# A change to a kernel

A Trainium2 kernel in raw Bass. Each change is traced through the code before it is run; then its result is given, and at the end why.

## The inputs

The reference program's inputs, by name, type and shape:

~~~text
x: float32 [4, 512, 256]
cond_64: float32 [4, 64]
fside_16xSxS_0: float32 [16, 512, 512]
mask_BxS_bk0: bool [4, 512]
L0_cond_wt: float32 [8, 256]
L0_cond_wg: float32 [8, 64]
L0_cond_w_gate: float32 [8, 256, 128]
L0_cond_w_up: float32 [8, 256, 128]
L0_cond_w_down: float32 [8, 128, 256]
L0_cond_sw_gate: float32 [256, 256]
L0_cond_sw_up: float32 [256, 256]
L0_cond_sw_down: float32 [256, 256]
L1_cond_g_in: float32 [256]
L1_cond_null_attn_bias: float32 [16]
L1_cond_Wq: float32 [256, 1024]
L1_cond_Wkv: float32 [256, 128]
L1_cond_Wo: float32 [1024, 256]
L1_cond_g_out: float32 [256]
~~~

## The kernel

This version passes the check below. Parts that the changes do not touch are left out, as marked.

~~~python
from contextlib import ExitStack
import concourse.bass as bass
from concourse import mybir
P = 128
F32 = mybir.dt.float32
F32R = mybir.dt.float32r
BF16 = mybir.dt.bfloat16
U8 = mybir.dt.uint8
I32 = mybir.dt.int32
ALU = mybir.AluOpType
ACT = mybir.ActivationFunctionType
AX_X = mybir.AxisListType.X
AX_XY = mybir.AxisListType.XY
BIG = 1e30
EPS = 1e-5
LEAK = 0.01
CREDIT = 2
def moe_then_attention(nc, x, cond, fside, mask, wt, wg, w_gate, w_up, w_down, sw_gate, sw_up, sw_down,
                       g_in, null_bias, w_q, w_kv, w_o, g_out, out):
    NB, S, H = x.shape
    E = w_gate.shape[0]
    M = w_gate.shape[2]
    NSH = sw_gate.shape[1] // M
    NU = NSH + E
    G = cond.shape[1]
    NH = fside.shape[0]
    INNER = w_q.shape[1]
    DH = INNER // NH
# ... lines 29 to 40 stand in the diff
        def sem(name):
            return ctx.enter_context(nc.semaphore(name))
# ... lines 43 to 48 stand in the diff
        xtl = sb("xtl", [P, KB, NB * S], F32R)
        wraw = sb("wraw", [P, NU * 3 * 256])
        wqh = sb("wqh", [P, KB, INNER], F32R)
        wql = sb("wql", [P, KB, INNER], F32R)
        wkvh = sb("wkvh", [P, KB, 3 * DH], F32R)
# ... lines 54 to 58 left out
        obuf = sb("obuf", [P, QT, H])
        ident = sb("ident", [P, P])
        identb = sb("identb", [P, P], BF16)
        small = hid[0:8, 1, :]
        wtT = sb("wtT", [P, KB, 8])
# ... lines 64 to 69 stand in the diff
        nbias = sb("nbias", [P, NH])
        gin = sb("gin", [P, KB])
        gout = sb("gout", [P, H])
        oc = sb("oc", [P, H])
        masku = obuf[0:1, 2:4, :].rearrange("p t h -> p (t h)").bitcast(U8)
        maskb = sb("maskb", [1, NB * S], BF16)
        onesb = sb("onesb", [1, P], BF16)
        live4 = sb("live4", [1, QT])
        pow2 = sb("pow2", [1, QT])
        livew = sb("livew", [1, 1])
        livei = sb("livei", [1, 1], I32)
# ... lines 81 to 84 left out
        w3 = sb("w3", [P, NT, 3, E], BF16)
        w3t = sb("w3t", [3 * E, NT * P], BF16)
# ... lines 87 to 97 left out
        with ExitStack() as early:
            wh = early.enter_context(nc.sbuf_tensor("wh", [P, NU, 3, 256], F32R))
            wl = early.enter_context(nc.sbuf_tensor("wl", [P, NU, 3, 256], F32R))
        qt_sb = sb("qt_sb", [P, PAIRS, NB, P])
# ... lines 102 to 107 left out
        yt = xtf[:, 0, :, :]
        xn = xtf[:, 1, :, :].rearrange("p k (t h) -> p (k t) h", h=H)
        wraw_u = wraw[:, :].rearrange("p (u w n) -> p u w n", u=NU, w=3)
# ... lines 111 to 121 stand in the diff
        wq_in = sem("wq_in")
        wo_in = sem("wo_in")
        vec_in = sem("vec_in")
        mask_in = sem("mask_in")
# ... lines 126 to 129 left out
        xt_tr = sem("xt_tr")
        xt_ev = sem("xt_ev")
        xt_high = sem("xt_high")
        xt_low = sem("xt_low")
        routed = sem("routed")
        dve_chain = sem("dve_chain")
        pool_chain = sem("pool_chain")
        w3_ready = sem("w3_ready")
        w3_tr = sem("w3_tr")
        w3_ev = sem("w3_ev")
        wh_done = sem("wh_done")
        wl_done = sem("wl_done")
        wqh_done = sem("wqh_done")
        wql_done = sem("wql_done")
        live_done = sem("live_done")
        g_ready = sem("g_ready")
        g_free = sem("g_free")
        u_ready = sem("u_ready")
        u_free = sem("u_free")
        wb_ready = sem("wb_ready")
        wb_free = sem("wb_free")
# ... lines 151 to 153 left out
        down_done = sem("down_done")
        y_free = sem("y_free")
        m_ready = sem("m_ready")
        m_free = sem("m_free")
# ... lines 158 to 168 left out
        xnl_done = sem("xnl_done")
        ob_ready = sem("ob_ready")
        ob_out = sem("ob_out")
        tiles_set = sem("tiles_set")
        q_ready = sem("q_ready")
        q_evac = sem("q_evac")
# ... lines 175 to 182 left out
        v_evac = sem("v_evac")
        s_ready = sem("s_ready")
        s_added = sem("s_added")
# ... lines 186 to 209 left out
        row_out = sem("row_out")
# ... lines 211 to 216 stand in the diff
                  ob_out)
        def wait_apart(eng, semaphore, value):
            eng.wait_ge(semaphore, value)
            eng.sem_inc(passed, 1)
        def split3(mm, acc, wa, wb_, ra, rb, first, last):
            mm(acc, wa, ra, start=first, stop=False)
            mm(acc, wa, rb, start=False, stop=False)
            return mm(acc, wb_, ra, start=False, stop=last)
        @block.sync
# ... lines 226 to 247 stand in the diff
            sp.dma_start(wq_raw, w_q.rearrange("(k p) n -> p k n", p=P)).then_inc(wq_in, 16)
            kvr = w_kv.rearrange("(k p) n -> p k n", p=P)
# ... lines 250 to 280 stand in the diff
                n[0] += 1
                ins.then_inc(pool_chain, 1)
                pool.wait_ge(pool_chain, n[0])
# ... lines 284 to 308 left out
            def after(b):
                wait_apart(pool, mv_done, (b + 1) * QT)
                pool.tensor_scalar(rstd[:, :], mv[:, :, 1], EPS, None, ALU.add).then_inc(ln_eps, 1)
                pool.wait_ge(ln_eps, b + 1)
                pool.tensor_tensor(rstd[:, :], rstd[:, :], half[:, :], ALU.pow).then_inc(rstd_done, 1)
                pool.wait_ge(oc_done, 1)
# ... lines 315 to 322 stand in the diff
            pool.wait_ge(down_done, CREDIT + TOT)
            pool.memset(kz[:, :, :, :], 0.0).then_inc(tiles_set, 1)
            pool.memset(v1[:, :, DH:D1], 1.0).then_inc(tiles_set, 1)
# ... lines 326 to 348 stand in the diff
                            for b in range(NB):
# ... lines 350 to 362 left out
                    for b in range(NB):
                        wait_apart(pool, ln_mv, t * NB + b + 1)
                        pool.tensor_scalar(rstd[:, b:b + 1], mv[:, b, 1:2], EPS, None, ALU.add).then_inc(ln_eps, 1)
# ... lines 366 to 372 stand in the diff
            act.dma_start(small[:, H:H + G], wg).then_inc(small_in, 16)
            act.dma_start(small[0:NB, H + P:H + P + G], cond).then_inc(small_in, 16)
            act.dma_start(small[0:NB, H + P + G:H + P + 2 * G], cond).then_inc(small_in, 16)
# ... lines 376 to 380 left out
            act.dma_start(nv1[:, 0:DH], cond[1].partition_broadcast(P)).then_inc(vec_in, 16)
            act.sem_inc(g_free, CREDIT)
            act.sem_inc(y_free, CREDIT)
# ... lines 384 to 403 stand in the diff
                act.wait_ge(down_done, n + 1)
                act.activation(huh[:, s % 2, :], hid[:, s % 2, :], ACT.Copy).then_inc(huh_done, 1)
            def xn_evac(b, k):
# ... lines 407 to 449 stand in the diff
                            act.wait_ge(tiles_set, 2)
                            act.activation(kz[0:DH, :, 0, :], proj_ps[0][0:DH, :].rearrange("p (b t) -> p b t", b=NB),
                                           ACT.Copy).then_inc(kv_evac, 1)
# ... lines 453 to 477 left out
                    for b in range(NB):
                        for i in range(2):
                            act.wait_ge(ot_ready, t * (2 * NB) + 2 * b + i + 1)
# ... lines 481 to 487 stand in the diff
            def link(ins):
                chain[0] += 1
                ins.then_inc(dve_chain, 1)
                dve.wait_ge(dve_chain, chain[0])
# ... lines 492 to 500 left out
            link(dve.tensor_copy(nvc[:, :], condT[:, 1:2].to_broadcast([P, P])))
            link(dve.memset(nkz[:, :], 0.0))
# ... lines 503 to 523 stand in the diff
            dve.wait_ge(consts, 3)
# ... lines 525 to 540 left out
            link(dve.tensor_copy(w3[:, :, 0, :], e_[:, :, :]))
            link(dve.tensor_tensor(c_[:, :, :], e_[:, :, :], w3[:, :, 0, :], ALU.subtract))
# ... lines 543 to 559 stand in the diff
                    .then_inc(hul_done, 1)
# ... lines 561 to 573 left out
            def add_moe(b, i):
                dve.wait_ge(m_ready, b * 4 + 1 + i)
                rows = xtok[:, bass.ds(b * QT + 2 * i, 2), :]
                dve.tensor_tensor(rows, rows, misc_ps[:, :].rearrange("p (t h) -> p t h", t=2), ALU.add)\
                    .then_inc(m_free, 1)
            def stats(b):
                wait_apart(dve, m_free, OC_M + b * 4 + 2)
                for t in range(QT):
                    dve.bn_stats(st6[:, t, :], xtok[:, bass.ds(b * QT + t, 1), :]
                                 .rearrange("p a h -> p (a h)")).then_inc(st_done, 1)
                wait_apart(dve, st_done, (b + 1) * QT)
                for t in range(QT):
                    dve.bn_aggr(mv[:, t, :], st6[:, t, :]).then_inc(mv_done, 1)
            def normalise(b):
                dve.wait_ge(rstd_done, b + 1)
                for t in range(QT):
                    dve.tensor_scalar(xn[:, t, :], xtok[:, bass.ds(b * QT + t, 1), :].rearrange("p a h -> p (a h)"),
                                      mv[:, t, 0:1], rstd[:, t:t + 1], ALU.subtract, ALU.mult).then_inc(xn_done, 1)
            def split_xn(b, k):
                dve.wait_ge(m_free, OC_M + b * 4 + 3 + k)
                dst = xth[:, k, bass.ds(b * S, S)]
                dve.tensor_copy(dst, yt[:, k, :]).then_inc(xnh_done, 1)
                dve.wait_ge(xnh_done, b * 2 + k + 1)
                dve.tensor_tensor(xtl[:, k, bass.ds(b * S, S)], yt[:, k, :], dst.bitcast(F32), ALU.subtract)\
                    .then_inc(xnl_done, 1)
            def experts(b, first):
                for s in range(NU):
# ... lines 601 to 606 stand in the diff
                    dve.wait_ge(leaked, n + 1)
                    if s >= NSH:
                        r = b * E + s - NSH
                        dve.wait_ge(wb_ready, r + 1)
                        dve.tensor_tensor(hid[:, s % 2, :], hid[:, s % 2, :], wb_ps[:, :], ALU.mult)\
                            .then_inc(wb_free, 1)
                        dve.wait_ge(wb_free, r + 2)
# ... lines 614 to 619 stand in the diff
                        if s in (2, 3):
                            add_moe(b - 1, s - 2)
                        if s == 4:
                            stats(b - 1)
                        if s == 5:
# ... lines 625 to 653 stand in the diff
                                for g in range(NG):
                                    dve.wait_ge(pv_ready, j * NW + b * NG + g + 1)
# ... lines 656 to 662 left out
                            for b in range(NB):
                                for g in range(NG):
                                    dve.wait_ge(s_ready, j * NW + b * NG + g + 1)
                                    if g == 0:
                                        if b >= 2:
                                            dve.wait_ge(pt_ready, 1 + j * NW + (b - 1) * NG)
                                        else:
                                            dve.wait_ge(pt_ready, 1 + j * NW)
# ... lines 671 to 677 stand in the diff
                                dve.wait_ge(s_max, j * NB + b + 1)
# ... lines 679 to 709 left out
                    for b in range(NB):
                        n = t * NB + b
                        acc = pv_ps[b % 2][:, 0:H]
# ... lines 713 to 715 left out
                        dve.bn_aggr(mv[:, b, :], st6[:, b, :]).then_inc(ln_mv, 1)
# ... lines 717 to 731 stand in the diff
            tr = nc.tensor.transpose
            pe.sem_inc(down_done, CREDIT)
            pe.wait_ge(consts, 2)
            pe.wait_ge(small_in, 64)
            for k in range(KB):
# ... lines 737 to 770 stand in the diff
                if s == 0:
                    pe.wait_ge(y_free, CREDIT + b * KB)
                for k in range(KB):
                    cols = slice(k * P, (k + 1) * P)
                    ins = split3(mm, y_ps[k][:, :], wh[:, s, 2, cols], wl[:, s, 2, cols],
                                 huh[:, s % 2, :], hul[:, s % 2, :], s == 0, s == NU - 1)
                ins.then_inc(down_done, 1)
# ... lines 778 to 783 left out
            def moe_rows(b, i):
                pe.wait_ge(y_free, CREDIT + (b + 1) * KB)
                pe.wait_ge(m_free, OC_M + b * 4 + i)
                for t in range(2):
                    for k in range(KB):
                        ins = tr(misc_ps[:, t * H + k * P:t * H + (k + 1) * P],
                                 yt[:, k, (2 * i + t) * P:(2 * i + t + 1) * P], ident[:, :])
                ins.then_inc(m_ready, 1)
            def xn_cols(b, k):
                pe.wait_ge(xn_done, (b + 1) * QT)
                pe.wait_ge(m_free, OC_M + b * 4 + 2 + k)
                for t in range(QT):
                    ins = tr(misc_ps[:, t * P:(t + 1) * P], xn[:, t, k * P:(k + 1) * P], ident[:, :])
                ins.then_inc(m_ready, 1)
            def experts(b, first):
                for s in range(NU):
                    n = b * NU + s
                    def product(acc, kind):
                        for k in range(KB):
                            cols = slice(k * M, (k + 1) * M)
                            ins = split3(mm, acc, wh[:, s, kind, cols], wl[:, s, kind, cols],
# ... lines 805 to 811 stand in the diff
                        wait_apart(pe, wb_free, b * E + s - NSH + 1)
                        mm(wb_ps[:, :], sel[:, s - NSH, :], w3t[:, bass.ds(b * S, S)], start=True, stop=True)\
                            .then_inc(wb_ready, 1)
                    pe.wait_ge(u_free, n + 1)
# ... lines 816 to 821 stand in the diff
                        if s in (2, 3):
# ... lines 823 to 870 stand in the diff
                                          lambda kk: wkvl[:, kk, 0:2 * DH], k)
                            ins.then_inc(kv_ready, 1)
                            wait_apart(pe, kv_evac, j * 3 + 3)
                            for b in range(NB):
                                ins = tr(proj_ps[0][:, b * DH:(b + 1) * DH], vt[:, b, :], ident[0:DH, 0:DH])
# ... lines 876 to 883 stand in the diff
                                for i in range(2):
                                    ins = mm(acc[:, i * 2 * P:(i + 1) * 2 * P], qt_sb[:, 2 * g + i, b, :],
# ... lines 886 to 904 left out
                            def weighted(b):
# ... lines 906 to 909 left out
                                values(b, NG - 1)
                            pe.wait_ge(ln_norm, 1 + t * NB)
# ... lines 912 to 919 stand in the diff
                            pe.reg_add(jobs, jobs, 1)
                    j = pe.snap(jobs, min_val=0, max_val=QT * QT)
# ... lines 922 to 933 left out
                    def out_project(b):
                        n = t * NB + b
                        pe.wait_ge(ot_evac, 2 * (n + 1))
                        if b >= 2:
                            pe.wait_ge(ln_norm, 1 + n - 1)
                        for jj in range(PAIRS):
# ... lines 940 to 950 stand in the diff
# ... lines 951 to 966 left out
~~~

## The check

Each version is built for the chip and then run in the instruction-level simulator with its race detector on. The run must end, and the outputs must be finite and agree with the reference within bounds. A version can fail by a data race, a semaphore race, a deadlock, NaN or inf, wrong values, a read of memory that it has not written, or a refusal by the build. The simulator fills memory that was never written with NaN and refuses most reads of bytes that still belong to an earlier tile.

## Change 1, to the kernel above

~~~diff
--- before.py
+++ after.py
@@ -29,12 +29,13 @@
     KB = H // P
     QT = S // P
     NT = NB * QT
+    NC = QT
     PAIRS = NH // 2
     HG = 4
     NG = NH // HG
     D1 = DH + 1
     NW = NB * NG
-    assert M == P and S == 512 and KB == 2 and DH == 64 and NB == 4 and NSH == 2 and NU % 2 == 0 and G == DH
+    assert M == P and S == 512 and KB == 2 and DH == 64 and NB == QT == 4 and NSH == 2 and NU % 2 == 0 and G == DH
     with ExitStack() as ctx:
         def sb(name, shape, dt=F32):
             return ctx.enter_context(nc.sbuf_tensor(name, shape, dt))
@@ -43,6 +44,7 @@
         bank = [ctx.enter_context(nc.psum_tensor(f"bank{i}", [P, 512], F32)) for i in range(8)]
         gate_ps, up_ps, wb_ps, y_ps, misc_ps = bank[0:2], bank[2:4], bank[4], bank[5:7], bank[7]
         logit_ps, pt_ps, pv_ps, proj_ps = bank[0:2], bank[2:4], bank[5:7], (bank[4], bank[7])
+        s_ps = (*logit_ps, *proj_ps)
         xtok = sb("xtok", [P, NT, H])
         xtf = sb("xtf", [P, 2, KB, S])
         xth = sb("xth", [P, KB, NB * S], F32R)
@@ -64,6 +66,7 @@
         wgT = sb("wgT", [G, 8])
         condT = sb("condT", [P, 4])
         gcol = hid[0:G, 0, :].rearrange("p (b t) -> p b t", b=NB)
+        glog = sb("glog", [P, NB, E])
         nkz = sb("nkz", [P, 2])
         nvc = sb("nvc", [P, P])
         nv1 = sb("nv1", [P, D1])
@@ -111,11 +114,9 @@
         bias = wraw[:, 0:NH * P].rearrange("p (h k) -> p h k", h=NH)
         wq_raw = wraw[:, NH * P:NH * P + KB * INNER].rearrange("p (k n) -> p k n", k=KB)
         wkv_raw = wraw[:, NH * P + KB * INNER:NH * P + KB * INNER + KB * 3 * DH].rearrange("p (k n) -> p k n", k=KB)
-        xth_q = xth[:, :, :].rearrange("p k (b s) -> p k b s", b=NB)
-        xtl_q = xtl[:, :, :].rearrange("p k (b s) -> p k b s", b=NB)
-        xtok_q = xtok[:, :, :].rearrange("p (b t) h -> p b t h", b=NB)
         mask_q = maskb[:, :].rearrange("o (b s) -> o b s", b=NB)
-        out_q = out.rearrange("b (t p) h -> b p t h", p=P)
+        out_t = out.rearrange("b (t p) h -> t p b h", p=P)
+        x_t = x.rearrange("b (t p) h -> t p b h", p=P)
         x_in = [sem(f"x_in{b}") for b in range(NB)]
         small_in = sem("small_in")
         w_in = [sem(f"w_in{i}") for i in range(1 + E // 2)]
@@ -211,6 +212,10 @@
         passed = sem("passed")
         block = ctx.enter_context(nc.Block())
         UNIT_IN = [0] * NSH + [1 + e // 2 for e in range(E)]
+        def tile_of(c):
+            return (c + QT - 1) & (QT - 1)
+        def chunk_of(tile):
+            return (tile + 1) & (QT - 1)
         OC_M = 2
         TOT = NB * NU
         primed = (s_added, pt_ready, wo_ready, alpha_done, o_added, on_done, ln_norm, v_evac, pt_evac, row_out,
@@ -226,22 +231,19 @@
         def _(sp):
             for semaphore in primed:
                 sp.sem_inc(semaphore, 1)
-            sp.dma_start(xtok[:, 0:QT, :], x[0].rearrange("(t p) h -> p t h", p=P)).then_inc(x_in[0], 16)
+            for c in range(NC):
+                sp.dma_start(xtok[:, c * NB:(c + 1) * NB, :], x_t[tile_of(c)]).then_inc(x_in[c], 16)
             for kind, src in ((0, sw_gate), (1, sw_up)):
                 for u in range(NSH):
                     sp.dma_start(wraw_u[:, u, kind, :].rearrange("p (k m) -> p k m", k=KB),
                                  src.rearrange("(k p) (u m) -> u p k m", p=P, u=NSH)[u]).then_inc(w_in[0], 16)
             sp.dma_start(wraw_u[:, 0:NSH, 2, :], sw_down.rearrange("(u p) h -> p u h", p=P)).then_inc(w_in[0], 16)
-            sp.dma_start(xtok[:, QT:2 * QT, :], x[1].rearrange("(t p) h -> p t h", p=P)).then_inc(x_in[1], 16)
             for i in range(E // 2):
                 for e in (2 * i, 2 * i + 1):
                     for kind, src in ((0, w_gate), (1, w_up)):
                         sp.dma_start(wraw_u[:, NSH + e, kind, :].rearrange("p (k m) -> p k m", k=KB),
                                      src[e].rearrange("(k p) m -> p k m", p=P)).then_inc(w_in[1 + i], 16)
                     sp.dma_start(wraw_u[:, NSH + e, 2, :], w_down[e]).then_inc(w_in[1 + i], 16)
-                if i < 2:
-                    sp.dma_start(xtok[:, (2 + i) * QT:(3 + i) * QT, :],
-                                 x[2 + i].rearrange("(t p) h -> p t h", p=P)).then_inc(x_in[2 + i], 16)
             sp.dma_start(wo[:, :, :], w_o.rearrange("(j p) h -> p j h", p=P)).then_inc(wo_in, 16)
             sp.wait_ge(wh_done, NU)
             sp.wait_ge(wl_done, NU)
@@ -250,31 +252,28 @@
             sp.dma_start(wkv_raw[:, :, 0:DH], kvr[:, :, DH:2 * DH]).then_inc(wq_in, 16)
             sp.dma_start(wkv_raw[:, :, DH:2 * DH], kvr[:, :, 0:DH]).then_inc(wq_in, 16)
             sp.dma_start(wkv_raw[:, :, 2 * DH:3 * DH], kvr[:, :, 0:DH]).then_inc(wq_in, 16)
-            with sp.Fori(0, NB) as b:
-                sp.wait_ge(ob_ready, b + 1)
-                sp.dma_start(out_q[b], obuf[:, :, :]).then_inc(ob_out, 16)
-            sp.wait_ge(ob_out, 1 + 16 * NB)
             sp.wait_ge(live_done, 1)
             live = sp.value_load(livei[0:1, 0:1], min_val=0, max_val=2 ** QT - 1)
             jobs = sp.alloc_register("sp_jobs")
-            tiles = sp.alloc_register("sp_tiles")
             sp.reg_mov(jobs, 0)
-            sp.reg_mov(tiles, 0)
-            with sp.Fori(0, QT) as q:
+            with sp.Fori(0, QT) as t:
+                q = (QT - 1) - t
                 with sp.If((live & ((2 << q) - 1)) > 0):
-                    with sp.Fori(0, q + 1) as k:
+                    with sp.Fori(0, q + 1) as back:
+                        k = (q - back).with_bounds(min_val=0, max_val=QT - 1)
                         with sp.If(((live >> k) & 1) > 0):
                             j = sp.snap(jobs, min_val=0, max_val=QT * QT)
                             sp.wait_ge(s_added, 1 + j * NW)
                             sp.dma_start(bias, fside[:, bass.ds(q * P, P), bass.ds(k * P, P)]
                                          .rearrange("h p k -> p h k")).then_inc(bias_in, 16)
                             sp.reg_add(jobs, jobs, 1)
-                    t = sp.snap(tiles, min_val=0, max_val=QT)
+                    sp.wait_ge(ob_out, 1 + 16 * NC)
                     for b in range(NB):
                         sp.wait_ge(row_done, t * NB + b + 1)
-                        sp.dma_start(out_q[b][:, bass.ds(q, 1), :], obuf[:, b:b + 1, :]).then_inc(row_out, 16)
+                        sp.dma_start(out_t[bass.ds(q, 1), :, b, :].rearrange("a p h -> p a h"),
+                                     obuf[:, b:b + 1, :]).then_inc(row_out, 16)
                     wait_apart(sp, row_out, 1 + t * (16 * NB) + 16 * NB)
-                    sp.reg_add(tiles, tiles, 1)
+            sp.wait_ge(ob_out, 1 + 16 * NC)
         @block.gpsimd
         def _(pool):
             def link(ins, n=[0]):
@@ -315,8 +314,8 @@
                 pool.wait_ge(ob_out, 1 + b * 16)
                 pool.tensor_tensor(obuf[:, :, :], xtok[:, bass.ds(b * QT, QT), :],
                                    oc[:, :].unsqueeze(1).to_broadcast([P, QT, H]), ALU.add).then_inc(ob_ready, 1)
-            with pool.Fori(0, NB) as b:
-                after(b)
+            with pool.Fori(0, NC) as c:
+                after(c)
             pool.wait_ge(wqh_done, 2)
             pool.tensor_tensor(wql[:, :, :], wq_raw, wqh[:, :, :].bitcast(F32), ALU.subtract).then_inc(wql_done, 1)
             pool.tensor_tensor(wkvl[:, :, :], wkv_raw, wkvh[:, :, :].bitcast(F32), ALU.subtract).then_inc(wql_done, 1)
@@ -326,23 +325,22 @@
             pool.wait_ge(live_done, 1)
             live = pool.value_load(livei[0:1, 0:1], min_val=0, max_val=2 ** QT - 1)
             jobs = pool.alloc_register("pool_jobs")
-            tiles = pool.alloc_register("pool_tiles")
             pool.reg_mov(jobs, 0)
-            pool.reg_mov(tiles, 0)
-            with pool.Fori(0, QT) as q:
+            with pool.Fori(0, QT) as t:
+                q = (QT - 1) - t
                 with pool.If((live & ((2 << q) - 1)) > 0):
-                    t = pool.snap(tiles, min_val=0, max_val=QT)
                     wait_apart(pool, on_done, 1 + t * NB)
                     for b in range(NB):
                         ins = pool.tensor_copy(ost[:, b, :, :], nv1[:, :].unsqueeze(1).to_broadcast([P, NH, D1]))
                     ins.then_inc(o_init, 1)
-                    with pool.Fori(0, q + 1) as k:
+                    with pool.Fori(0, q + 1) as back:
+                        k = (q - back).with_bounds(min_val=0, max_val=QT - 1)
                         with pool.If(((live >> k) & 1) > 0):
                             j = pool.snap(jobs, min_val=0, max_val=QT * QT)
                             wait_apart(pool, bias_in, j * 16 + 16)
-                            with pool.If(k < q):
+                            with pool.If(back > 0):
                                 pool.memset(nop1[:, :], 0.0).then_inc(bias_masked, 1)
-                            with pool.If(k >= q):
+                            with pool.If(back < 1):
                                 pool.affine_select(out=bias, in_=bias, compare_op=ALU.is_ge, fill=-BIG, base=0,
                                                    pattern=[[0, NH], [-1, P]], channel_multiplier=1)\
                                     .then_inc(bias_masked, 1)
@@ -366,7 +364,6 @@
                         pool.wait_ge(ln_eps, NB + t * NB + b + 1)
                         pool.tensor_tensor(rstd[:, b:b + 1], rstd[:, b:b + 1], half[:, 0:1], ALU.pow)\
                             .then_inc(ln_rstd, 1)
-                    pool.reg_add(tiles, tiles, 1)
         @block.scalar
         def _(act):
             act.dma_start(small[:, 0:H], wt).then_inc(small_in, 16)
@@ -384,20 +381,16 @@
             def weight_high(u):
                 act.wait_ge(w_in[UNIT_IN[u]], 16 * (5 if u < NSH else 6))
                 act.activation(wh[:, u, :, :], wraw_u[:, u, :, :], ACT.Copy).then_inc(wh_done, 1)
-            for b in range(NB):
+            for c in range(NC):
                 for k in range(KB):
-                    act.wait_ge(xt_tr, KB * b + k + 1)
-                    if b >= 2 and k == 0:
-                        act.wait_ge(routed, b - 1)
-                        act.wait_ge(xt_low, b - 1)
-                    act.activation(xtf[:, b % 2, k, :], bank[2 * (b % 2) + k][:, :], ACT.Copy).then_inc(xt_ev, 1)
-                if b == 0:
-                    weight_high(0)
-                    weight_high(1)
+                    act.wait_ge(xt_tr, KB * c + k + 1)
+                    if c >= 2 and k == 0:
+                        act.wait_ge(routed, c - 1)
+                        act.wait_ge(xt_low, c - 1)
+                    act.activation(xtf[:, c % 2, k, :], bank[2 * (c % 2) + k][:, :], ACT.Copy).then_inc(xt_ev, 1)
+                weight_high(c)
             act.wait_ge(dve_chain, CENTRED)
             act.activation(rt[1][:, :, :], rt[1][:, :, :], ACT.Exp, scale=0.5).then_inc(routed, 1)
-            for u in range(NSH, NU):
-                weight_high(u)
             def unit_high(b, s):
                 n = b * NU + s
                 act.wait_ge(u_free, n + 1 + CREDIT)
@@ -407,43 +400,62 @@
                 act.wait_ge(m_ready, b * 4 + 3 + k)
                 act.activation(yt[:, k, :], misc_ps[:, :], ACT.Copy, scale=gin[:, k:k + 1]).then_inc(m_free, 1)
             act.wait_ge(vec_in, 64)
-            act.wait_ge(xt_low, NB)
+            act.wait_ge(xt_low, NC)
+            def sum_evac(b):
+                act.wait_ge(down_done, CREDIT + (b + 1) * NU)
+                act.wait_ge(xnl_done, b * 2)
+                for k in range(KB):
+                    act.activation(yt[:, k, :], y_ps[k][:, :], ACT.Copy).then_inc(y_free, 1)
+            def store(b):
+                act.wait_ge(ob_ready, b + 1)
+                act.dma_start(out_t[bass.ds(tile_of(b), 1)].rearrange("a p b h -> p (a b) h"), obuf[:, :, :]).then_inc(ob_out, 16)
             def experts(b, first):
                 for s in range(NU):
                     if s >= 1:
                         unit_high(b, s - 1)
+                    elif not first:
+                        unit_high(b - 1, NU - 1)
                     act.wait_ge(g_ready, b * NU + s + 1)
                     act.wait_ge(hul_done, b * NU + s + 1)
                     act.activation(hid[:, s % 2, :], gate_ps[s % 2][:, :], ACT.Copy).then_inc(g_free, 1)
-                    if s in (6, 7) and not first:
-                        xn_evac(b - 1, s - 6)
-                unit_high(b, NU - 1)
-                act.wait_ge(down_done, CREDIT + (b + 1) * NU)
-                act.wait_ge(xnl_done, b * 2)
-                for k in range(KB):
-                    act.activation(yt[:, k, :], y_ps[k][:, :], ACT.Copy).then_inc(y_free, 1)
+                    if first and s + NC < NU:
+                        weight_high(s + NC)
+                    if first and s == NU - 1:
+                        act.wait_ge(wq_in, 64)
+                        act.activation(wqh[:, :, :], wq_raw, ACT.Copy).then_inc(wqh_done, 1)
+                        act.activation(wkvh[:, :, :], wkv_raw, ACT.Copy).then_inc(wqh_done, 1)
+                    if not first:
+                        if s == 0:
+                            sum_evac(b - 1)
+                        if s in (6, 7):
+                            xn_evac(b - 1, s - 6)
+                        if s == 8:
+                            store(b - 1)
             experts(0, True)
-            with act.Fori(1, NB) as b:
+            with act.Fori(1, NC) as b:
                 experts(b, False)
+            unit_high(NC - 1, NU - 1)
+            sum_evac(NC - 1)
+            def q_evacuate(t):
+                for j in range(PAIRS):
+                    act.wait_ge(q_ready, t * PAIRS + j + 1)
+                    act.activation(qt_sb[:, j, :, :].rearrange("p b t -> p (b t)"), logit_ps[j % 2][:, :], ACT.Copy,
+                                   scale=float(DH) ** -0.5).then_inc(q_evac, 1)
+            q_evacuate(0)
             for k in range(KB):
-                xn_evac(NB - 1, k)
-            act.wait_ge(wq_in, 64)
-            act.activation(wqh[:, :, :], wq_raw, ACT.Copy).then_inc(wqh_done, 1)
-            act.activation(wkvh[:, :, :], wkv_raw, ACT.Copy).then_inc(wqh_done, 1)
+                xn_evac(NC - 1, k)
+            store(NC - 1)
             act.wait_ge(live_done, 1)
             live = act.value_load(livei[0:1, 0:1], min_val=0, max_val=2 ** QT - 1)
             jobs = act.alloc_register("act_jobs")
-            tiles = act.alloc_register("act_tiles")
             act.reg_mov(jobs, 0)
-            act.reg_mov(tiles, 0)
-            with act.Fori(0, QT) as q:
+            with act.Fori(0, QT) as t:
+                q = (QT - 1) - t
                 with act.If((live & ((2 << q) - 1)) > 0):
-                    t = act.snap(tiles, min_val=0, max_val=QT)
-                    for j in range(PAIRS):
-                        act.wait_ge(q_ready, t * PAIRS + j + 1)
-                        act.activation(qt_sb[:, j, :, :].rearrange("p b t -> p (b t)"), proj_ps[j % 2][:, :], ACT.Copy,
-                                       scale=float(DH) ** -0.5).then_inc(q_evac, 1)
-                    with act.Fori(0, q + 1) as k:
+                    with act.If(t > 0):
+                        q_evacuate(t)
+                    with act.Fori(0, q + 1) as back:
+                        k = (q - back).with_bounds(min_val=0, max_val=QT - 1)
                         with act.If(((live >> k) & 1) > 0):
                             j = act.snap(jobs, min_val=0, max_val=QT * QT)
                             act.wait_ge(kv_ready, j + 1)
@@ -481,7 +493,6 @@
                             act.activation(ssb[:, 1, 8 * (b % 2) + 4 * i:8 * (b % 2) + 4 * i + 4, :]
                                            .rearrange("p h t -> p (h t)"), pt_ps[i][:, :], ACT.Copy)\
                                 .then_inc(ot_evac, 1)
-                    act.reg_add(tiles, tiles, 1)
         @block.vector
         def _(dve):
             chain = [0]
@@ -503,21 +514,25 @@
             link(dve.tensor_copy(nkz[0:DH, 0:1], condT[0:DH, 0:1]))
             link(dve.tensor_copy(nkz[DH:P, 1:2], condT[DH:P, 0:1]))
             dve.memset(nv1[:, DH:D1], 1.0).then_inc(small_ev, 1)
-            for b in range(NB):
-                cols = slice(b * S, (b + 1) * S)
-                dve.wait_ge(xt_ev, KB * (b + 1))
-                dve.tensor_copy(xth[:, :, cols], xtf[:, b % 2, :, :]).then_inc(xt_high, 1)
-                dve.wait_ge(xt_high, b + 1)
-                dve.tensor_tensor(xtl[:, :, cols], xtf[:, b % 2, :, :], xth[:, :, cols].bitcast(F32),
+            for c in range(NC):
+                cols = slice(c * S, (c + 1) * S)
+                dve.wait_ge(xt_ev, KB * (c + 1))
+                dve.tensor_copy(xth[:, :, cols], xtf[:, c % 2, :, :]).then_inc(xt_high, 1)
+                dve.wait_ge(xt_high, c + 1)
+                dve.tensor_tensor(xtl[:, :, cols], xtf[:, c % 2, :, :], xth[:, :, cols].bitcast(F32),
                                   ALU.subtract).then_inc(xt_low, 1)
             full = [P, NT, E]
             e_, c_, k_, o_ = rt
-            dve.wait_ge(routed, NB)
-            link(dve.tensor_copy(c_[:, :, :].rearrange("p t e -> p (t e)"), wb_ps[:, 0:NT * E]))
+            dve.wait_ge(routed, NC)
+            link(dve.tensor_copy(glog[:, :, :].rearrange("p b e -> p (b e)"), wb_ps[:, NT * E:(NT + NB) * E]))
+            link(dve.tensor_tensor(c_[:, :, :].rearrange("p (c b) e -> p c (b e)", b=NB),
+                                   wb_ps[:, 0:NT * E].rearrange("p (c n) -> p c n", c=NC),
+                                   glog[:, :, :].rearrange("p b e -> p (b e)").unsqueeze(1)
+                                   .to_broadcast([P, NC, NB * E]), ALU.add))
             link(dve.reduce_max(r1[0][:, :, 0], c_[:, :, :], AX_X))
             link(dve.tensor_tensor(c_[:, :, :], c_[:, :, :], r1[0][:, :, :].to_broadcast(full), ALU.subtract))
             assert chain[0] == CENTRED, chain[0]
-            dve.wait_ge(routed, NB + 1)
+            dve.wait_ge(routed, NC + 1)
             link(dve.reduce_sum(r1[0][:, :, 0], c_[:, :, :], AX_X))
             link(dve.reciprocal(r1[0][:, :, :], r1[0][:, :, :]))
             link(dve.tensor_tensor(e_[:, :, :], c_[:, :, :], r1[0][:, :, :].to_broadcast(full), ALU.mult))
@@ -543,17 +558,19 @@
             link(dve.tensor_copy(w3[:, :, 1, :], c_[:, :, :]))
             link(dve.tensor_tensor(e_[:, :, :], c_[:, :, :], w3[:, :, 1, :], ALU.subtract))
             dve.tensor_copy(w3[:, :, 2, :], e_[:, :, :]).then_inc(w3_ready, 1)
-            dve.wait_ge(w3_tr, 1)
-            dve.tensor_copy(w3t[:, 0:NT * P // 2], wb_ps[0:3 * E, :].bitcast(BF16)).then_inc(w3_ev, 1)
-            dve.wait_ge(w3_tr, 2)
-            dve.tensor_copy(w3t[:, NT * P // 2:NT * P], misc_ps[0:3 * E, :].bitcast(BF16)).then_inc(m_free, 1)
-            dve.wait_ge(mask_in, 16)
-            link(dve.tensor_scalar(maskb[:, :], masku[:, :], -1.0, BIG, ALU.add, ALU.mult))
-            link(dve.tensor_reduce(live4[:, :], masku[:, :].rearrange("o (b k s) -> o k b s", b=NB, k=QT),
-                                   AX_XY, ALU.max))
-            link(dve.tensor_tensor(live4[:, :], live4[:, :], pow2[:, :], ALU.mult))
-            link(dve.reduce_sum(livew[:, :], live4[:, :], AX_X))
-            dve.tensor_copy(livei[:, :], livew[:, :]).then_inc(live_done, 1)
+            def weights_kept():
+                dve.wait_ge(w3_tr, 1)
+                dve.tensor_copy(w3t[:, 0:NT * P // 2], wb_ps[0:3 * E, :].bitcast(BF16)).then_inc(w3_ev, 1)
+                dve.wait_ge(w3_tr, 2)
+                dve.tensor_copy(w3t[:, NT * P // 2:NT * P], misc_ps[0:3 * E, :].bitcast(BF16)).then_inc(m_free, 1)
+            def mask_and_live():
+                dve.wait_ge(mask_in, 16)
+                link(dve.tensor_scalar(maskb[:, :], masku[:, :], -1.0, BIG, ALU.add, ALU.mult))
+                link(dve.tensor_reduce(live4[:, :], masku[:, :].rearrange("o (b k s) -> o k b s", b=NB, k=QT),
+                                       AX_XY, ALU.max))
+                link(dve.tensor_tensor(live4[:, :], live4[:, :], pow2[:, :], ALU.mult))
+                link(dve.reduce_sum(livew[:, :], live4[:, :], AX_X))
+                dve.tensor_copy(livei[:, :], livew[:, :]).then_inc(live_done, 1)
             def unit_low(b, s):
                 dve.wait_ge(huh_done, b * NU + s + 1)
                 dve.tensor_tensor(hul[:, s % 2, :], hid[:, s % 2, :], huh[:, s % 2, :].bitcast(F32), ALU.subtract)\
@@ -601,6 +618,10 @@
                     n = b * NU + s
                     if s >= 1:
                         unit_low(b, s - 1)
+                    elif not first:
+                        unit_low(b - 1, NU - 1)
+                    if first and s == NSH:
+                        weights_kept()
                     dve.wait_ge(g_free, n + 1 + CREDIT)
                     dve.scalar_tensor_tensor(out=hid[:, s % 2, :], in0=hid[:, s % 2, :], scalar=LEAK,
                                              in1=hid[:, s % 2, :], op0=ALU.mult, op1=ALU.max).then_inc(leaked, 1)
@@ -614,6 +635,8 @@
                     dve.wait_ge(u_ready, n + 1)
                     dve.tensor_tensor(hid[:, s % 2, :], hid[:, s % 2, :], up_ps[s % 2][:, :], ALU.mult)\
                         .then_inc(u_free, 1)
+                    if first and s == NU // 2:
+                        mask_and_live()
                     if first and s == NU - 1:
                         null_row()
                     if not first:
@@ -625,29 +648,27 @@
                             normalise(b - 1)
                         if s in (6, 7):
                             split_xn(b - 1, s - 6)
-                unit_low(b, NU - 1)
             experts(0, True)
-            with dve.Fori(1, NB) as b:
+            with dve.Fori(1, NC) as b:
                 experts(b, False)
+            unit_low(NC - 1, NU - 1)
             for i in range(2):
-                add_moe(NB - 1, i)
-            stats(NB - 1)
-            normalise(NB - 1)
+                add_moe(NC - 1, i)
+            stats(NC - 1)
+            normalise(NC - 1)
             for k in range(KB):
-                split_xn(NB - 1, k)
-            dve.wait_ge(ob_out, 1 + 16 * NB)
+                split_xn(NC - 1, k)
             live = dve.value_load(livei[0:1, 0:1], min_val=0, max_val=2 ** QT - 1)
             jobs = dve.alloc_register("dve_jobs")
-            tiles = dve.alloc_register("dve_tiles")
             dve.reg_mov(jobs, 0)
-            dve.reg_mov(tiles, 0)
-            with dve.Fori(0, QT) as q:
+            with dve.Fori(0, QT) as t:
+                q = (QT - 1) - t
                 with dve.If((live & ((2 << q) - 1)) > 0):
-                    t = dve.snap(tiles, min_val=0, max_val=QT)
                     dve.wait_ge(null_ready, t + 1)
                     dve.tensor_tensor(mstate[:, :, :], proj_ps[0][:, 0:NB * NH].rearrange("p (b h) -> p b h", b=NB),
                                       nbias[:, :].unsqueeze(1).to_broadcast([P, NB, NH]), ALU.add).then_inc(m_init, 1)
-                    with dve.Fori(0, q + 1) as k:
+                    with dve.Fori(0, q + 1) as back:
+                        k = (q - back).with_bounds(min_val=0, max_val=QT - 1)
                         with dve.If(((live >> k) & 1) > 0):
                             j = dve.snap(jobs, min_val=0, max_val=QT * QT)
                             def gather(b):
@@ -671,7 +692,7 @@
                                             dve.wait_ge(wo_ready, 1 + t * NB)
                                     hs = slice(g * HG, (g + 1) * HG)
                                     dve.tensor_tensor(ssb[:, b % 2, hs, :],
-                                                      logit_ps[g % 2][:, :].rearrange("p (h k) -> p h k", h=HG),
+                                                      s_ps[g][:, :].rearrange("p (h k) -> p h k", h=HG),
                                                       bias[:, hs, :], ALU.add).then_inc(s_added, 1)
                                 dve.wait_ge(s_added, 1 + j * NW + (b + 1) * NG)
                                 dve.reduce_max(mx[:, :], ssb[:, b % 2, :, :], AX_X).then_inc(s_max, 1)
@@ -717,15 +738,15 @@
                         dve.wait_ge(ln_rstd, n + 1)
                         if b == 0:
                             dve.wait_ge(row_out, 1 + t * (16 * NB))
+                            dve.wait_ge(ob_out, 1 + 16 * NC)
                         dve.tensor_scalar(obuf[:, b, :], acc, mv[:, b, 0:1], rstd[:, b:b + 1],
                                           ALU.subtract, ALU.mult).then_inc(ln_norm, 1)
                         dve.wait_ge(ln_norm, 1 + n + 1)
                         dve.tensor_tensor(obuf[:, b, :], obuf[:, b, :], gout[:, :], ALU.mult).then_inc(ln_scale, 1)
                         dve.wait_ge(ln_scale, n + 1)
                         dve.tensor_tensor(obuf[:, b, :], obuf[:, b, :],
-                                          xtok[:, bass.ds(b * QT + q, 1), :].rearrange("p a h -> p (a h)"),
+                                          xtok[:, bass.ds(chunk_of(q) * NB + b, 1), :].rearrange("p a h -> p (a h)"),
                                           ALU.add).then_inc(row_done, 1)
-                    dve.reg_add(tiles, tiles, 1)
         @block.tensor
         def _(pe):
             mm = nc.tensor.matmul
@@ -737,34 +758,37 @@
                 tr(misc_ps[:, 8 * k:8 * k + 8], small[:, k * P:(k + 1) * P], ident[0:8, 0:8])
             tr(misc_ps[0:G, 16:24], small[:, H:H + G], ident[0:8, 0:8])
             tr(misc_ps[:, 24:28], small[0:NB, H + P:H + 2 * P], ident[0:NB, 0:NB]).then_inc(small_tr, 1)
-            for b in range(NB):
-                pe.wait_ge(x_in[b], 16)
+            for c in range(NC):
+                pe.wait_ge(x_in[c], 16)
                 for k in range(KB):
-                    if b >= 2:
-                        pe.wait_ge(xt_ev, KB * (b - 2) + k + 1)
-                    for t in range(QT):
-                        ins = tr(bank[2 * (b % 2) + k][:, t * P:(t + 1) * P],
-                                 xtok[:, b * QT + t, k * P:(k + 1) * P], ident[:, :])
+                    if c >= 2:
+                        pe.wait_ge(xt_ev, KB * (c - 2) + k + 1)
+                    for b in range(NB):
+                        ins = tr(bank[2 * (c % 2) + k][:, b * P:(b + 1) * P],
+                                 xtok[:, c * NB + b, k * P:(k + 1) * P], ident[:, :])
                     ins.then_inc(xt_tr, 1)
-                if b == 0:
+                if c == 0:
                     pe.wait_ge(small_ev, 1)
-                pe.wait_ge(xt_ev, KB * (b + 1))
-                for t in range(QT):
-                    acc = wb_ps[:, (b * QT + t) * E:(b * QT + t + 1) * E]
+                    for b in range(NB):
+                        mm(wb_ps[:, (NT + b) * E:(NT + b + 1) * E], gcol[:, b, :], wgT[:, :], start=True, stop=True)
+                pe.wait_ge(xt_ev, KB * (c + 1))
+                for b in range(NB):
+                    acc = wb_ps[:, (c * NB + b) * E:(c * NB + b + 1) * E]
                     for k in range(KB):
-                        mm(acc, xtf[:, b % 2, k, t * P:(t + 1) * P], wtT[:, k, :], start=(k == 0), stop=False)
-                    ins = mm(acc, gcol[:, b, :], wgT[:, :], start=False, stop=True)
+                        ins = mm(acc, xtf[:, c % 2, k, b * P:(b + 1) * P], wtT[:, k, :],
+                                 start=(k == 0), stop=(k == KB - 1))
                 ins.then_inc(routed, 1)
-            pe.wait_ge(w3_ready, 1)
-            for i, dst in enumerate((wb_ps, misc_ps)):
-                view = dst[0:3 * E, :].bitcast(BF16)
-                for t in range(NT // 2):
-                    ins = tr(view[:, t * P:(t + 1) * P],
-                             w3[:, i * NT // 2 + t, :, :].rearrange("p k e -> p (k e)"), identb[:, :])
-                ins.then_inc(w3_tr, 1)
-            pe.wait_ge(w3_ev, 1)
-            pe.wait_ge(m_free, 1)
-            pe.wait_ge(xt_low, NB)
+            pe.wait_ge(xt_low, NC)
+            def weights_transposed():
+                pe.wait_ge(w3_ready, 1)
+                for i, dst in enumerate((wb_ps, misc_ps)):
+                    view = dst[0:3 * E, :].bitcast(BF16)
+                    for n in range(NT // 2):
+                        ins = tr(view[:, n * P:(n + 1) * P],
+                                 w3[:, i * NT // 2 + n, :, :].rearrange("p k e -> p (k e)"), identb[:, :])
+                    ins.then_inc(w3_tr, 1)
+                pe.wait_ge(w3_ev, 1)
+                pe.wait_ge(m_free, 1)
             def down(b, s):
                 n = b * NU + s
                 pe.wait_ge(hul_done, n + 1 + CREDIT)
@@ -805,7 +829,10 @@
                                          xth[:, k, bass.ds(b * S, S)], xtl[:, k, bass.ds(b * S, S)],
                                          k == 0, k == KB - 1)
                         return ins
-                    pe.wait_ge(wl_done, s + 1)
+                    if first:
+                        pe.wait_ge(wl_done, s + 1)
+                        if s == NSH:
+                            weights_transposed()
                     pe.wait_ge(g_free, n + 1)
                     product(gate_ps[s % 2][:, :], 0).then_inc(g_ready, 1)
                     if s >= NSH:
@@ -816,6 +843,8 @@
                     product(up_ps[s % 2][:, :], 1).then_inc(u_ready, 1)
                     if s >= 1:
                         down(b, s - 1)
+                    elif not first:
+                        down(b - 1, NU - 1)
                     if first and s == NU - 1:
                         null_row()
                     if not first:
@@ -823,48 +852,61 @@
                             moe_rows(b - 1, s - 2)
                         if s in (6, 7):
                             xn_cols(b - 1, s - 6)
-                down(b, NU - 1)
             experts(0, True)
-            with pe.Fori(1, NB) as b:
+            with pe.Fori(1, NC) as b:
                 experts(b, False)
+            down(NC - 1, NU - 1)
+            def project(acc, high, low, tile):
+                first_col = chunk_of(tile) * S
+                for k in range(KB):
+                    ins = split3(mm, acc, high(k), low(k), xth[:, k, bass.ds(first_col, S)],
+                                 xtl[:, k, bass.ds(first_col, S)], k == 0, k == KB - 1)
+                return ins
+            def q_project(t, j):
+                if isinstance(t, int) and j < 2:
+                    pe.wait_ge(g_free, TOT + CREDIT)
+                if j >= 2:
+                    pe.wait_ge(q_evac, t * PAIRS + j - 1)
+                project(logit_ps[j % 2][:, :], lambda k: wqh[:, k, j * P:(j + 1) * P],
+                        lambda k: wql[:, k, j * P:(j + 1) * P], (QT - 1) - t).then_inc(q_ready, 1)
+            pe.wait_ge(wql_done, 2)
+            for j in range(PAIRS // 2):
+                q_project(0, j)
             for i in range(2):
-                moe_rows(NB - 1, i)
+                moe_rows(NC - 1, i)
+            for j in range(PAIRS // 2, PAIRS):
+                q_project(0, j)
             for k in range(KB):
-                xn_cols(NB - 1, k)
-            pe.wait_ge(wql_done, 2)
-            pe.wait_ge(xnl_done, 2 * NB)
-            pe.wait_ge(m_free, OC_M + 4 * NB)
-            pe.wait_ge(wb_free, 1 + NB * E)
+                xn_cols(NC - 1, k)
+            pe.wait_ge(m_free, OC_M + 4 * NC)
+            pe.wait_ge(wb_free, 1 + NC * E)
+            pe.wait_ge(u_free, TOT + CREDIT)
             pe.wait_ge(live_done, 1)
             live = pe.value_load(livei[0:1, 0:1], min_val=0, max_val=2 ** QT - 1)
             jobs = pe.alloc_register("pe_jobs")
-            tiles = pe.alloc_register("pe_tiles")
             pe.reg_mov(jobs, 0)
-            pe.reg_mov(tiles, 0)
-            def project(acc, high, low, tile):
-                for k in range(KB):
-                    ins = split3(mm, acc, high(k), low(k), xth_q[:, k, :, bass.ds(tile * P, P)],
-                                 xtl_q[:, k, :, bass.ds(tile * P, P)], k == 0, k == KB - 1)
-                return ins
-            with pe.Fori(0, QT) as q:
+            with pe.Fori(0, QT) as t:
+                q = (QT - 1) - t
                 with pe.If((live & ((2 << q) - 1)) > 0):
-                    t = pe.snap(tiles, min_val=0, max_val=QT)
-                    for j in range(PAIRS):
-                        if j >= 2:
-                            pe.wait_ge(q_evac, t * PAIRS + j - 1)
-                        project(proj_ps[j % 2][:, :], lambda k: wqh[:, k, j * P:(j + 1) * P],
-                                lambda k: wql[:, k, j * P:(j + 1) * P], q).then_inc(q_ready, 1)
+                    with pe.If(t > 0):
+                        j = pe.snap(jobs, min_val=0, max_val=QT * QT)
+                        pe.wait_ge(s_added, 1 + j * NW)
+                        for j in range(PAIRS):
+                            q_project(t, j)
                     pe.wait_ge(q_evac, (t + 1) * PAIRS)
                     for b in range(NB):
                         for j in range(PAIRS):
                             ins = mm(proj_ps[0][:, b * NH + 2 * j:b * NH + 2 * j + 2], qt_sb[:, j, b, :], nkz[:, :],
                                      start=True, stop=True)
                     ins.then_inc(null_ready, 1)
-                    with pe.Fori(0, q + 1) as k:
+                    with pe.Fori(0, q + 1) as back:
+                        k = (q - back).with_bounds(min_val=0, max_val=QT - 1)
                         with pe.If(((live >> k) & 1) > 0):
                             j = pe.snap(jobs, min_val=0, max_val=QT * QT)
                             pe.wait_ge(m_init, t + 1)
                             pe.wait_ge(v_evac, 1 + j)
+                            pe.wait_ge(s_added, 1 + j * NW)
+                            pe.wait_ge(xnl_done, (chunk_of(k) + 1) * KB)
                             project(proj_ps[0][:, :], lambda kk: wkvh[:, kk, DH:3 * DH],
                                     lambda kk: wkvl[:, kk, DH:3 * DH], k)
                             ins = project(proj_ps[1][:, :], lambda kk: wkvh[:, kk, 0:2 * DH],
@@ -876,8 +918,10 @@
                             ins.then_inc(v_ready, 1)
                             def logits(b, g):
                                 w = j * NW + b * NG + g
-                                acc = logit_ps[g % 2]
-                                wait_apart(pe, s_added, 1 + (w - 1 if b * NG + g >= 2 else j * NW))
+                                acc = s_ps[g]
+                                wait_apart(pe, s_added, 1 + (w - NG + 1 if b > 0 else j * NW))
+                                if b == 0 and g == 0:
+                                    pe.wait_ge(v_evac, 1 + j + 1)
                                 mm(acc[:, :].rearrange("p (h k) -> p h k", h=HG), onesb[:, :],
                                    mask_q[:, b:b + 1, bass.ds(k * P, P)].to_broadcast([1, HG, P]),
                                    start=True, stop=False)
@@ -912,8 +956,6 @@
                             for b in range(NB):
                                 for g in range(NG):
                                     logits(b, g)
-                                if b == 0:
-                                    pe.wait_ge(v_evac, 1 + j + 1)
                                 if b >= 1:
                                     weighted(b - 1)
                             weighted(NB - 1)
@@ -940,11 +982,12 @@
                             ins = mm(pv_ps[b % 2][:, 0:H], ssb[:, 1, 8 * (b % 2) + jj, :], wo[:, jj, :],
                                      start=(jj == 0), stop=(jj == PAIRS - 1))
                         ins.then_inc(wo_ready, 1)
-                    for b in range(NB):
+                    out_transposes(0)
+                    for b in range(1, NB):
                         out_transposes(b)
-                        out_project(b)
-                    pe.reg_add(tiles, tiles, 1)
-CENTRED = 14
+                        out_project(b - 1)
+                    out_project(NB - 1)
+CENTRED = 15
 _INS = ["x", "cond_64", "fside_16xSxS_0", "mask_BxS_bk0", "L0_cond_wt", "L0_cond_wg", "L0_cond_w_gate",
         "L0_cond_w_up", "L0_cond_w_down", "L0_cond_sw_gate", "L0_cond_sw_up", "L0_cond_sw_down", "L1_cond_g_in",
         "L1_cond_null_attn_bias", "L1_cond_Wq", "L1_cond_Wkv", "L1_cond_Wo", "L1_cond_g_out"]
~~~

### Trace

1. Hunks in order.
- Setup: NC=QT, an NB==QT assert, `s_ps` (banks 0, 1, 4, 7), `glog` [P,NB,E], views `out_t`/`x_t`, `tile_of`/`chunk_of`.
- SP: all x chunks load first by tile. The ob stores leave SP, and the attention loop runs q downward with t as loop index. New `ob_out` waits appear.
- Pool: `after` loops over chunks. The wql/wkvl subtractions stay after that loop. k becomes q-back.
- ACT: `weight_high` is spread out, the last unit and sum evacuation are deferred, `store` is added, wqh/wkvh are made in experts(0), and `q_evacuate(0)` comes before the last `xn_evac`.
- DVE: conditional logits are added through `glog`; `weights_kept` and `mask_and_live` move into experts(0); `unit_low` is deferred; scores are read from `s_ps`; xtok is read by chunk.
- PE: conditional logits are computed once, `weights_transposed` and `down` are moved, Q for t=0 is projected early, projections read contiguous chunk columns, and logits use four banks. Output projection is staggered.
- CENTRED goes from 14 to 15.

2. Does the layout stay consistent? `tile_of` gives 3,0,1,2 for c=0..3; `chunk_of(3)`=0, `chunk_of(0)`=1, `chunk_of(2)`=3. xtok row is c*NB+b, xtf column b*P, xth column c*S+b*P, and w3 row c*NB+b. `moe_rows` and `add_moe` use four P-wide pieces per chunk, and NB==QT makes b*QT equal to c*NB. The final read `chunk_of(q) * NB + b` finds the same row. The mask stays batch-major and is sliced by k. These agree.

3. Is `glog` sound? PE writes wb_ps columns from NT*E before any chunk-0 routing matmul. The code reaches s=8, so with NSH=2 and even NU at least 10, E is 8 or more; at E=8 the columns are 128..159 of 512. A later `start=True` clears bits in the bank, not data, by the Trainium skill's PSUM page. Each routing group closes before the next opens. DVE waits `routed` >= 4, copies to SBUF, then adds with one PSUM operand and one SBUF operand. The added link raises the chain count from 14 to 15, matching CENTRED.

4. Do the split weights still arrive? ACT does units 0..3 in the x loop, then at s=0 unit 4, up to s=5 unit 9 (NU=10). PE at s waits `wl_done` s+1. Unit 4 is converted after `g_ready` 1, which needs only unit 0. Pool's wl lines are left out; the count needed at each step is already obtainable. At s=9 ACT waits `wq_in` 64. SP issues those loads after `wh_done` 10 and `wl_done` 10, both independent of that wait. No cycle is printed here.

5. The moved `weights_transposed`: PE at s=2 waits `w3_ready`, transposes, then waits `w3_ev` and `m_free` 1. DVE at s=2 first does unit_low(0,1), needing ACT's unit_high(0,1), whose `down_done` wait is 2, equal to CREDIT. Then `weights_kept` evacuates both banks. PE's first wb product comes after these waits. `mask_and_live` at s=5 reads `masku` in obuf; Pool first writes obuf after `mv_done` 4, which comes from DVE's later `stats(0)`. That read is ordered.

6. Deferral across chunks, b=1, s=0: ACT does unit_high(0,9), copies gate 10 into hid slot 0, then `sum_evac(0)` waits `down_done` 2+10. PE issues down(0,9) after up product 10, with hul from DVE's unit_low(0,9) at the top of s=0. Then y_free rises to 4 and PE's down(1,0) waits CREDIT+2=4. The chain advances. For b=3 the same lines run with 32 and 8.

7. Is `store` live? In iteration b=1, s=8, ACT waits `ob_ready` 1. Pool's after(0) needs `mv_done` 4, from DVE stats(0) at s=4, and `ob_out` 1, which is primed. Iteration 3 stores chunk 2, so `ob_out` becomes 1+48=49. Pool's after(3) needs exactly 49 for obuf. Its first wait is `mv_done` (3+1)*4 = 16.

8. Who supplies the last four of `mv_done`? Inside the loop DVE runs stats(0), stats(1), stats(2), giving 12. `stats(NC - 1)` is after the loop, behind `add_moe(NC - 1, i)`. That waits `m_ready` 3*4+1+i, so 13 and 14. The numbering `b * 4 + 1 + i` with b=0, i=0 waits for 1, so moe_rows and xn_cols provide the count, four per chunk. After chunks 0..2 it is 12. The thirteenth comes from PE's moe_rows(3,0).

9. What precedes moe_rows(3,0) on PE now? After `down(NC - 1, NU - 1)`:
`pe.wait_ge(wql_done, 2)`
then q_project(0,0) to q_project(0,3), and only then `moe_rows(NC - 1, i)`. In the old code the wql_done wait stood after both moe_rows and xn_cols.

10. Who raises `wql_done`? Pool, with two `.then_inc(wql_done, 1)` placed after
`with pool.Fori(0, NC) as c: after(c)`.
The loop's fourth trip starts with `wait_apart(pool, mv_done, 16)`. Could ACT's earlier wqh work free it? `wqh_done` is 2 early, but Pool reads that wait only after the loop. Could another increment reach wql_done? It is not in `primed`. The printed producers are the two subtractions of wql and wkvl, both after the loop.

11. Cycle: PE waits wql_done 2 <- Pool is held in after(3) by mv_done 16 (at 12) <- DVE is held in add_moe(3,0) by m_ready 13 (at 12) <- PE's moe_rows(3,0) sits behind the first wait in PE's stream. ACT meanwhile finishes sum_evac(3) and stops in q_evacuate(0) at q_ready 1; SP stops in its own waits. No timing changes this, because each wait is in one engine's program order. It is independent of the mask contents, since none of these lines is inside an If.

12. Remaining places, briefly. Q uses banks 0 and 1 after g_free 42. K/V projection rewrites banks 4 and 7 after `s_added` 1+j*NW, and logits for b>0 wait w-3, the same bank's previous reader. `v_evac` 1+j+1 precedes the first logits into bank 4. The final rows wait for `ob_out` 65 on both DVE and SP. PE and DVE reach none of this.

13. Weighing: nothing printed before the end of experts(3) shows a race, an unwritten read or an illegal operand; the register views such as `out_t[bass.ds(...)]` carry slight build risk. The wait cycle among PE, Pool and DVE is certain on every schedule and comes first. The forecast is a hang in the hand-over from experts to attention.

Verdict before the run: it deadlocks (chance of passing: 3 in 100).

### Result

The version deadlocked.

~~~text
DeadlockException: Deadlock detected!
simulate(): machine quiescent with 17 timeline(s) still parked — deadlock:
  core 0 I-1508: parked on SemWait { wait: SyncWait { sync_type: semaphore, id: 144, ant_name: Some("m_ready"), wait_mode: sem_ge_imm, wait_value: Some(13), wait_reg: None }, receive_overhead_ns: 7 }
  core 0 I-2604: parked on SemWait { wait: SyncWait { sync_type: semaphore, id: 131, ant_name: Some("wql_done"), wait_mode: sem_ge_imm, wait_value: Some(2), wait_reg: None }, receive_overhead_ns: 12 }
  core 0 I-302: parked on SemWait { wait: SyncWait { sync_type: semaphore, id: 153, ant_name: Some("mv_done"), wait_mode: sem_ge_reg, wait_value: None, wait_reg: Some("Pool_tmp_299") }, receive_overhead_ns: 8 }
  core 0 I-3414: parked on SemWait { wait: SyncWait { sync_type: semaphore, id: 159, ant_name: Some("ob_out"), wait_mode: sem_ge_imm, wait_value: Some(65), wait_reg: None }, receive_overhead_ns: 0 }
  core 0 I-763: parked on SemWait { wait: SyncWait { sync_type: semaphore, id: 161, ant_name: Some("q_ready"), wait_mode: sem_ge_imm, wait_value: Some(1), wait_reg: None }, receive_overhead_ns: 8 }
[cut]
~~~

## Trying a fix

Step 11 found this cycle: PE parks on `wql_done` 2, DVE on `m_ready` 13, Pool on `mv_done` (16 by its register); ACT on `q_ready` 1 and SP on `ob_out` 65 wait outside it. The list is cut. Pool must subtract before `after(NC - 1)`, keeping the early Q projection.

~~~diff
--- before.py
+++ after.py
@@ -315,9 +315,10 @@
                 pool.tensor_tensor(obuf[:, :, :], xtok[:, bass.ds(b * QT, QT), :],
                                    oc[:, :].unsqueeze(1).to_broadcast([P, QT, H]), ALU.add).then_inc(ob_ready, 1)
-            with pool.Fori(0, NC) as c:
+            with pool.Fori(0, NC - 1) as c:
                 after(c)
             pool.wait_ge(wqh_done, 2)
             pool.tensor_tensor(wql[:, :, :], wq_raw, wqh[:, :, :].bitcast(F32), ALU.subtract).then_inc(wql_done, 1)
             pool.tensor_tensor(wkvl[:, :, :], wkv_raw, wkvh[:, :, :].bitcast(F32), ALU.subtract).then_inc(wql_done, 1)
+            after(NC - 1)
             pool.wait_ge(down_done, CREDIT + TOT)
             pool.memset(kz[:, :, :, :], 0.0).then_inc(tiles_set, 1)
~~~

Three trips need only `mv_done` 12, and `wqh_done` 2 comes from `experts(0)`, so `wql_done` reaches 2 before the last chunk's statistics are needed. The counts of `after` and the wait for `down_done` before the memsets stay. The attention half has never run; its four score banks, register views and staggered output projection against left-out waits may hide a second fault. Chance of passing: 66 in 100.

The patched version passed the check.

The run confirms that the hang is gone and the whole kernel passes; nothing ran on a chip. The patch cures the fault and keeps the early Q projection. It gives up only that the last `after` may run ahead of the two subtractions. The forecast's "need only `mv_done` 12" is too narrow: those three trips of `after` also wait for `oc_done` 1 and for `ob_out`, up to 33.

## Why change 1 failed

The deciding rule comes from the code: each engine's waits stand in program order, and here they form a ring.

In the passing kernel the same Pool order was safe, because PE waited for `wql_done` only after both `moe_rows` and `xn_cols` of the last batch.

The debugging page of the Trainium skill names unsatisfiable semaphore waits as a cause of hangs, so a chip would hang too (not run).

The trace in hindsight. The forecast was right, by the real cause. Steps 8 to 11 decided it, and they hold. Steps 4, 5, 6 and 12 rest on NU = 10. Step 3 only bounds it from below, but the printed lines fix it: the routing product of `wtT[:, k, :]`, 8 columns wide, goes into an `acc` of E columns, so E = 8, and NSH = 2. The cycle does not depend on it. Step 10 named only the printed producers of `wql_done`; the message settles that it had not reached 2. Step 4 left Pool's wl lines unseen; the last chunk being reached shows that they did not block. Step 13's doubt about the register views is settled: the failing version was built, and the patched version ran to the end and passed. That pass also shows that nothing in the parts that step 12 read briefly fails this check.

To carry over. When a wait is moved earlier on one engine to start work sooner, find where its producer stands in the other engine's stream, and check every wait before it, the last trip of a loop included, for one that needs, directly or through other engines, work now placed behind the moved wait.
